# A change to a kernel

A Trainium2 kernel in raw Bass. Each change is traced through the code before it is run; then its result is given, and at the end why.

## The inputs

The reference program's inputs, by name, type and shape:

~~~text
x: float32 [32, 112, 256]
ctx_1024: float32 [32, 375, 256]
mask_1xSxS2_ff0: float32 [1, 112, 375]
g_xattn: float32 [1]
g_ffn: float32 [1]
L0_xattn_kernel_q: float32 [1, 1, 256, 256]
L0_xattn_kernel_k: float32 [1, 1, 256, 256]
L0_xattn_kernel_v: float32 [1, 1, 256, 256]
L0_xattn_bias_q: float32 [256]
L0_xattn_bias_k: float32 [256]
L0_xattn_bias_v: float32 [256]
L0_ffn_q_w: float32 [256, 256]
L0_ffn_q_b: float32 [256]
L0_ffn_k_w: float32 [256, 128]
L0_ffn_k_b: float32 [128]
L0_ffn_v_w: float32 [256, 128]
L0_ffn_v_b: float32 [128]
L0_ffn_o_w: float32 [256, 256]
L0_ffn_o_b: float32 [256]
L0_ffn_router_w: float32 [256, 8]
L0_ffn_router_b: float32 [8]
L0_ffn_w1: float32 [8, 256, 512]
L0_ffn_b1: float32 [8, 512]
L0_ffn_w2: float32 [8, 512, 256]
L0_ffn_b2: float32 [8, 256]
~~~

## The kernel

This version passes the check below. Parts that the changes do not touch are left out, as marked.

~~~python
from contextlib import ExitStack
import concourse.bass as bass
from concourse import mybir
ALU = mybir.AluOpType
ACT = mybir.ActivationFunctionType
AX = mybir.AxisListType
F32 = mybir.dt.float32
F32R = mybir.dt.float32r
BF16 = mybir.dt.bfloat16
U32 = mybir.dt.uint32
I32 = mybir.dt.int32
B, S, D = 32, 112, 256
S2 = 375
S2E = S2 + S2 % 2
KP, KC = 125, 3
DC = D // 128
H, KPH = 16, 8
LAT = H * KPH
STRIPS, SH = 4, 4
E, F = 8, 512
FC = F // 128
T = B * S
TILE = 128
CAP = T + TILE
NT = (2 * T + E * (TILE - 1)) // TILE
NT += -NT % 4
ROW = D + 4
EPS = 1e-5
C_ID = 0
C_TRI = C_ID + 128
C_SELQ = C_TRI + 128
C_DESC = C_SELQ + SH
C_BASE = C_DESC + E
C_P = C_BASE + E
C_TOK = C_P + 1
C_J = C_TOK + B
C_K = C_J + NT
C_N = C_K + T // TILE
def constants():
# ... lines 40 to 43 left out
    c[:, C_TRI:C_TRI + 128] = p[:, None] < p[None, :]
    for j in range(SH):
        c[:, C_SELQ + j] = (p % 32) // KPH == j
    c[:, C_DESC:C_DESC + E] = E - np.arange(E)
# ... lines 48 to 51 left out
    c[:, C_K:C_N] = TILE * np.arange(T // TILE)
    return c
def flamingo_block(nc, A, out):
    with ExitStack() as ctx:
        def sb(name, shape, dt=F32):
            return ctx.enter_context(nc.sbuf_tensor(name, shape, dt))
        def pb(name, shape, dt=F32):
            return ctx.enter_context(nc.psum_tensor(name, shape, dt))
        def sem(name):
            return ctx.enter_context(nc.semaphore(name))
        rows_d = nc.dram_tensor("rows_d", (E * CAP, ROW), F32, kind="Internal").ap()
        y_d = nc.dram_tensor("y_d", (2 * T, D), F32, kind="Internal").ap()
# ... lines 64 to 119 left out
        hsT = sb("hsT", [128, 2, DC, S])
        q_hi = sb("q_hi", [128, S], F32R)
        q_lo = sb("q_lo", [128, S], F32R)
        k_hi = sb("k_hi", [128, S], F32R)
        k_lo = sb("k_lo", [128, S])
        kx_hi = sb("kx_hi", [128, SH, S], F32R)
        kx_lo = sb("kx_lo", [128, SH, S], F32R)
        vx = sb("vx", [S, 2, H, KPH + 1])
        mx = sb("mx", [S, 2, H])
# ... lines 129 to 202 left out
        pa = pb("pa", [128, 2, 512])
        ps = pb("ps", [128, 2, 512])
        pt = pb("pt", [128, 2, 512])
        pm = [pb("pm0", [128, 512]), pb("pm1", [128, 512])]
# ... lines 207 to 252 left out
        s_qkv = sem("s_qkv")
        s_q_hi = sem("s_q_hi")
        s_k_hi = sem("s_k_hi")
        s_kx_hi = sem("s_kx_hi")
        s_q_lo = sem("s_q_lo")
        s_k_lo = sem("s_k_lo")
        s_kx_lo = sem("s_kx_lo")
        s_vx = sem("s_vx")
        s_s0 = sem("s_s0")
        s_s1 = sem("s_s1")
        s_max0 = sem("s_max0")
        s_max1 = sem("s_max1")
        s_sub0 = sem("s_sub0")
        s_sub1 = sem("s_sub1")
# ... lines 267 to 335 left out
        s_dsti = sem("s_dsti")
        s_yb = sem("s_yb")
        s_yt = sem("s_yt")
        s_ysc = [sem("s_ysc0"), sem("s_ysc1")]
        s_td = sem("s_td")
        s_tr = sem("s_tr")
        s_trv = sem("s_trv")
        s_y1 = sem("s_y1")
        s_yin = [sem("s_yin0"), sem("s_yin1"), sem("s_yin2"), sem("s_yin3")]
        s_ysum = sem("s_ysum")
        s_out_d = sem("s_out_d")
        s_started = sem("s_started")
        def pos(n):
            return max(n, 0) if isinstance(n, int) else n
        def held(eng, n):
            return n if isinstance(n, int) else eng.to_reg(n)
        LAST = 5
        P_EXP = SH * S
        SETUP = 14
        def pipeline(eng, iteration):
            def live(i):
                return lambda lag: 0 <= i - lag < B
            lo, hi = LAST + 1, B - 2
            for i in range(-1, lo):
                iteration(i, i % 2, live(i))
            with eng.Fori(lo, hi - 1, 2) as i:
                iteration(i, 0, lambda lag: True)
                iteration(i + 1, 1, lambda lag: True)
            for i in range(hi, B + LAST):
                iteration(i, i % 2, live(i))
        def tile_pipeline(eng, tiles):
            live = lambda t: 0 <= t < NT
            for t in range(-1, 4):
                tiles(t, t % 4, live)
            with eng.Fori(4, NT - 7, 4) as t:
                for k in range(4):
                    tiles(t + k, k, lambda t: True)
            for t in range(NT - 4, NT + 2):
                tiles(t, t % 4, live)
        block = ctx.enter_context(nc.Block())
        @block.sync
        def _(sp):
            nc.sync.dma_start(con[:], A["con"]).then_inc(s_con, 16)
            first = [
                (wk, A["wk"].rearrange("(c p) n -> p c n", p=128)), (wv, A["wv"].rearrange("(c p) n -> p c n", p=128)),
                (bv, A["bv"].partition_broadcast(32)), (gates[:], A["gates"]),
            ]
            rest = [
                (bk[:], A["bk"]), (wq[:], A["wq"].rearrange("(c p) n -> p c n", p=128)), (bq[:], A["bq"]),
                (maskT[:], A["maskT"]), (fq_raw, A["q_w"].rearrange("(c p) n -> p c n", p=128)),
                (fk[:], A["k_w"].rearrange("(c p) n -> p c n", p=128)), (fv[:], A["v_w"].rearrange("(c p) n -> p c n", p=128)),
                (fq_b[:], A["q_b"]), (fk_b[:], A["k_b"]), (fv_b[:], A["v_b"]), (ow[:], A["o_w"][0:LAT, :]), (ob[:], A["ob"]),
                (ob_row[:], A["o_b"].partition_broadcast(S)), (rw[:], A["router_w"].rearrange("(c p) n -> p c n", p=128)),
                (rb[:], A["router_b"].partition_broadcast(S)),
            ]
            assert len(first) == N_FIRST and len(rest) == N_REST
            def load_batch(b, u):
                static = isinstance(b, int)
                sp.wait_ge(s_xn, pos(b - 1))
                nc.sync.dma_start(xb[:, b:b + 1, :] if static else xb[:, bass.ds(b, 1), :],
                                  (A["x"][b:b + 1] if static else A["x"][bass.ds(b, 1)]).rearrange("b p f -> p b f"))\
                    .then_inc(s_xin[u], 16)
                sp.wait_ge(s_ctxT, pos(b - 1))
                nc.sync.dma_start(ctx_in[:, u:u + 1, :, :].rearrange("p o c n -> p o (c n)"),
                                  (A["ctx"][b:b + 1] if static else A["ctx"][bass.ds(b, 1)]).rearrange("b p f -> p b f"))\
                    .then_inc(s_ctx[u], 16)
            load_batch(0, 0)
            for t, src in first:
                nc.sync.dma_start(t, src).then_inc(s_first, 16)
            for t, src in rest:
                nc.sync.dma_start(t, src).then_inc(s_w, 16)
            load_batch(1, 1)
            with sp.Fori(2, B - 1, 2) as b:
                load_batch(b, 0)
                load_batch(b + 1, 1)
            sp.wait_ge(s_zidx, 1)
            for e in range(E // 2):
                r = sp.value_load(zidx[0:1, e:e + 1], min_val=e * CAP, max_val=e * CAP + T)
                nc.sync.dma_start(rows_d[bass.ds(r, TILE), :], zrow[:]).then_inc(s_pad, 16)
            sp.wait_ge(s_table, 2)
            for u in range(2):
                sp.wait_ge(s_scat[u], 16 * B)
            sp.wait_ge(s_pad, 16 * E)
            def load_tile(t, u):
                if not (isinstance(t, int) and t < 4):
                    sp.wait_ge(s_xtT, t - 3)
                    sp.wait_ge(s_dst, t - 3)
                r = sp.value_load(table_r[0:1, t:t + 1] if isinstance(t, int) else table_r[0:1, bass.ds(t, 1)],
                                  min_val=0, max_val=(E - 1) * CAP + T)
                nc.sync.dma_start(xt[:, u, :], rows_d[bass.ds(r, TILE), :]).then_inc(s_xt[u], 16)
            for k in range(4):
                load_tile(k, k)
            with sp.Fori(4, NT - 3, 4) as t:
                for k in range(4):
                    load_tile(t + k, k)
            for u in range(2):
                sp.wait_ge(s_ysc[u], 8 * NT)
            for g in range(B // 2):
                sp.wait_ge(s_ysum, pos(g - 3))
                nc.sync.dma_start(yin[g % 4].rearrange("p (b n) -> p b n", b=2),
                                  y_d[4 * S * g:4 * S * (g + 1), :].rearrange("(b p w) n -> p b (w n)", b=2, w=2))\
                    .then_inc(s_yin[g % 4], 16)
            sp.wait_ge(s_out_d, 16 * (B // 2))
        @block.tensor
        def _(pe):
            mm = nc.tensor.matmul
            pe.wait_ge(s_con, 16)
            def iteration(i, par, live):
                u = lambda lag: (par - lag) % 2
                b = lambda lag: i - lag
                if live(0):
                    pe.wait_ge(s_vp_b, pos(i))
                    pe.wait_ge(s_vp_a, pos(i))
                    pe.wait_ge(s_ctx[u(0)], 8 * (i - u(0) + 2))
                    for d in range(DC):
                        for c in range(KC):
                            last = nc.tensor.transpose(pa[:, d, c * KP:(c + 1) * KP],
                                                       ctx_in[:, u(0), c, d * 128:(d + 1) * 128], ident[0:KP, 0:KP])
                    last.then_inc(s_ctxT, 1)
                def keys_on_partitions(half_):
                    for h in range(8):
                        last = nc.tensor.transpose(pt[0:S, h // SH, (h % SH) * S:(h % SH + 1) * S],
                                                   probs[:, 8 * half_ + h, :], ident[0:S, 0:S])
                    return last
                if live(3):
                    pe.wait_ge(s_exp0, b(3) + 1)
                    pe.wait_ge(s_ao, pos(b(3)))
                    keys_on_partitions(0).then_inc(s_T0, 1)
                if live(4):
                    pe.wait_ge(s_aoT_sb, b(4) + 1)
                    if live(2):
                        pe.wait_ge(s_att, b(2) + 1)
                    else:
                        pe.wait_ge(s_lg, b(4))
                    mm(pm[1][0:S, 0:D], aoT[:, u(4), :], ow[:, :], start=True, stop=True)
                    for m in range(DC):
                        last = mm(pm[1][:, D + m * S:D + (m + 1) * S], ow[:, m * 128:(m + 1) * 128], aoT[:, u(4), :],
                                  start=True, stop=True)
                    last.then_inc(s_mla, 1)
                if isinstance(i, int) and i == 0:
                    pe.wait_ge(s_bv, 8)
                    pe.wait_ge(s_setup, SETUP)
                    pe.wait_ge(s_w, 16 * N_REST)
                if live(2):
                    pe.wait_ge(s_hs, b(2) + 1)
                    if live(4):
                        pe.wait_ge(s_aoT_sb, b(4) + 1)
                    else:
                        pe.wait_ge(s_qpT, pos(i))
                    for d in range(DC):
                        last = nc.tensor.transpose(pm[0][:, d * S:(d + 1) * S], hs[:, u(2), d * 128:(d + 1) * 128],
                                                   ident[0:S, 0:S])
                    last.then_inc(s_hsT, 1)
                def context_keys(m, w, x, start=False, stop=False):
                    for d in range(DC):
                        last = mm(pa[:, m, 0:S2E], w[:, d, m * 128:(m + 1) * 128], x[:, d, :],
                                  start=start and d == 0, stop=stop and d == DC - 1)
                    return last
                if live(0):
                    pe.wait_ge(s_ctx_hi0, i + 1)
                    pe.wait_ge(s_ctx_hi1, i + 1)
                    pe.wait_ge(s_ctx_lo0, i + 1)
                    context_keys(0, wk_hi, ctx_hi, start=True)
                    context_keys(0, wk_lo, ctx_hi)
                    pe.wait_ge(s_ctx_lo1, i + 1)
                    context_keys(0, wk_hi, ctx_lo, stop=True).then_inc(s_kpa, 1)
                if live(2):
                    pe.wait_ge(s_hsT_sb, b(2) + 1)
                    for w, o in ((fq, 0), (fk, S)):
                        for d in range(DC):
                            mm(pm[0][:, o:o + S], w[:, d, :], hsT[:, u(2), d, :], start=d == 0, stop=d == DC - 1)
                    for d in range(DC):
                        last = mm(pm[0][0:S, 2 * S:2 * S + LAT], hsT[:, u(2), d, :], fv[:, d, :],
                                  start=d == 0, stop=d == DC - 1)
                    last.then_inc(s_qkv, 1)
                if live(4):
                    pe.wait_ge(s_mlaT, b(4) + 1)
                    pe.wait_ge(s_row, b(4) + 1)
                    for d in range(DC):
                        last = mm(pm[1][0:S, 0:E], mlaT[:, u(4), d, :], rw[:, d, :], start=d == 0, stop=d == DC - 1)
                    last.then_inc(s_rt, 1)
                if live(3):
                    pe.wait_ge(s_exp1, b(3) + 1)
                    pe.wait_ge(s_pT0, b(3) + 1)
                    keys_on_partitions(1).then_inc(s_T1, 1)
                if live(0):
                    pe.wait_ge(s_xn, i + 1)
                    if live(4):
                        pe.wait_ge(s_lg, b(4) + 1)
                    elif live(2):
                        pe.wait_ge(s_att, b(2) + 1)
                    else:
                        pe.wait_ge(s_xnT_sb, pos(i))
                    for d in range(DC):
                        last = nc.tensor.transpose(pm[1][:, d * S:(d + 1) * S], xn[:, u(0), d * 128:(d + 1) * 128],
                                                   ident[0:S, 0:S])
                    last.then_inc(s_xnT, 1)
                    context_keys(1, wk_hi, ctx_hi, start=True)
                    context_keys(1, wk_lo, ctx_hi)
                    context_keys(1, wk_hi, ctx_lo, stop=True).then_inc(s_kpb, 1)
                def score(k, half_):
                    st = slice(32 * (2 * half_ + k), 32 * (2 * half_ + k) + 32)
                    for q, x in ((q_hi, kx_hi), (q_lo, kx_hi), (q_hi, kx_lo)):
                        last = mm(ps[0:S, k, 0:SH * S], q[st, :], x[st, :, :].rearrange("p j s -> p (j s)"),
                                  start=q is q_hi and x is kx_hi, stop=x is kx_lo)
                    return last
                def weighted(*heads):
                    if live(3):
                        for h in heads:
                            last = mm(pt[0:S, 0, h * (KPH + 1):(h + 1) * (KPH + 1)], pT[:, h, :], vx[:, u(3), h, :],
                                      start=True, stop=True)
                            if h == H - 1:
                                last.then_inc(s_av, 1)
                if live(2):
                    pe.wait_ge(s_kx_hi, b(2) + 1)
                    pe.wait_ge(s_q_lo, b(2) + 1)
                    pe.wait_ge(s_kx_lo, b(2) + 1)
                    pe.wait_ge(s_sub1, pos(b(2)))
                    if live(5):
                        pe.wait_ge(s_run, b(5) + 1)
                    score(0, 0)
                    score(1, 0).then_inc(s_s0, 1)
                if live(3):
                    pe.wait_ge(s_pT1, b(3) + 1)
                weighted(0, 1, 2)
                if live(0):
                    pe.wait_ge(s_xnT_sb, i + 1)
                    if live(2):
                        pe.wait_ge(s_vx, b(2) + 1)
                    else:
                        pe.wait_ge(s_qpT, pos(i))
                for m in range(DC):
                    if live(0):
                        for d in range(DC):
                            last = mm(pm[0][:, m * S:(m + 1) * S], wq[:, d, m * 128:(m + 1) * 128], xnT[:, u(0), d, :],
                                      start=d == 0, stop=d == DC - 1)
                        if m == DC - 1:
                            last.then_inc(s_qp, 1)
                    weighted(3 + m)
                if live(1):
                    pe.wait_ge(s_kpT, b(1) + 1)
                    pe.wait_ge(s_qpT, b(1) + 1)
                    if live(0):
                        pe.wait_ge(s_xnT_sb, i + 1)
                    else:
                        pe.wait_ge(s_lg, b(4) + 1)
                for c in range(KC):
                    if live(1):
                        for d in range(DC):
                            last = mm(pm[1][0:KP, c * S:(c + 1) * S], kpT[:, u(1), d, c * KP:(c + 1) * KP],
                                      qpT[:, u(1), d, :], start=d == 0, stop=d == DC - 1)
                        if c == KC - 1:
                            last.then_inc(s_sc, 1)
                    weighted(5 + c)
                def value(c, d):
                    o = pa[0:KP, c // 2, (c % 2) * D:(c % 2 + 1) * D]
                    if d == 0:
                        mm(o, one[0:32, 0:KP], bv_sum2[:], start=True, stop=False)
                    mm(o, ctx_hi[:, d, c * KP:(c + 1) * KP], wv_hi[:, d, :], start=False, stop=False)
                    mm(o, ctx_hi[:, d, c * KP:(c + 1) * KP], wv_lo[:, d, :], start=False, stop=False)
                    return mm(o, ctx_lo[:, d, c * KP:(c + 1) * KP], wv_hi[:, d, :], start=False, stop=d == DC - 1)
                if live(0):
                    pe.wait_ge(s_kpT0, i + 1)
                for n in range(2 * DC):
                    if live(0):
                        last = value(n // DC, n % DC)
                        if n == 2 * DC - 1:
                            last.then_inc(s_vpa, 1)
                    weighted(8 + n)
                if live(0):
                    pe.wait_ge(s_kpT, i + 1)
                    for d in range(DC):
                        last = value(2, d)
                    last.then_inc(s_vpb, 1)
                if live(1):
                    pe.wait_ge(s_lgT, b(1) + 1)
                    pe.wait_ge(s_vp_a, b(1) + 1)
                    pe.wait_ge(s_vp_b, b(1) + 1)
                for c in range(KC):
                    if live(1):
                        last = mm(pm[1][0:S, 0:D], lgT[:, u(1), c, :], vp[:, u(1), c, :], start=c == 0, stop=c == KC - 1)
                        if c == KC - 1:
                            last.then_inc(s_out, 1)
                    weighted(*((12, 13), (14,), (15,))[c])
                if live(2):
                    pe.wait_ge(s_sub0, b(2) + 1)
                    score(0, 1)
                if live(4):
                    pe.wait_ge(s_oh, b(4) + 1)
                    if not live(2):
                        pe.wait_ge(s_sub1, B)
                        pe.wait_ge(s_run, b(4))
                    mm(ps[:, 1, P_EXP:P_EXP + E], tri[:, :], oh[:, u(4), :], start=True, stop=True)
                    mm(ps[:, 1, P_EXP + E:P_EXP + 2 * E], one[:, :], oh[:, u(4), :], start=True, stop=True)\
                        .then_inc(s_prefix, 1)
                if live(2):
                    score(1, 1).then_inc(s_s1, 1)
                if live(3):
                    pe.wait_ge(s_ao, b(3) + 1)
                    if live(0):
                        pe.wait_ge(s_qpT, i + 1)
                    elif live(2):
                        pe.wait_ge(s_vx, b(2) + 1)
                    else:
                        pe.wait_ge(s_aoT_sb, b(4) + 1)
                    nc.tensor.transpose(pm[0][:, 0:S], ao[:, u(3), :, :].rearrange("p h d -> p (h d)"),
                                        ident[0:S, 0:S]).then_inc(s_aoT, 1)
            pipeline(pe, iteration)
            pe.wait_ge(s_table, 2)
            pe.wait_ge(s_experts, 16 * 6)
            pe.wait_ge(s_run, B)
            def expert(t):
                return pe.value_load(table_e[0:1, t:t + 1] if isinstance(t, int) else table_e[0:1, bass.ds(t, 1)],
                                     min_val=0, max_val=E - 1)
            def tiles(t, par, live):
                v, v1 = par % 2, (par + 1) % 2
                if live(t):
                    e = expert(t)
                    pe.wait_ge(s_xtT_sb, t + 1)
                    pe.wait_ge(s_hb, pos(t - 1))
                    for d in range(DC):
                        last = mm(pa[:, v, :], xtT[:, v, d, :], w1[:, bass.ds(e, 1), d, :].rearrange("p o f -> p (o f)"),
                                  start=d == 0, stop=d == DC - 1)
                    last.then_inc(s_h1, 1)
                if live(t + 1):
                    q1 = (par + 1) % 4
                    pe.wait_ge(s_xt[q1], 4 * (t + 1 - q1) + 16)
                    pe.wait_ge(s_xtT_sb, pos(t))
                    for d in range(DC):
                        last = nc.tensor.transpose(pm[v1][:, d * TILE:(d + 1) * TILE],
                                                   xt[:, q1, d * 128:(d + 1) * 128], ident)
                    last.then_inc(s_xtT, 1)
                if live(t - 2):
                    e2 = expert(t - 2)
                    pe.wait_ge(s_hT_sb, pos(t - 1))
                    pe.wait_ge(s_yb, pos(t - 3))
                    for f in range(FC):
                        last = mm(pt[:, v, 0:D], hT[:, v, f, :], w2[:, bass.ds(e2, 1), f, :].rearrange("p o f -> p (o f)"),
                                  start=f == 0, stop=f == FC - 1)
                    last.then_inc(s_h2, 1)
                if live(t - 1):
                    pe.wait_ge(s_hg, pos(t))
                    pe.wait_ge(s_hT_sb, pos(t - 2))
                    for f in range(FC):
                        last = nc.tensor.transpose(ps[:, v1, f * TILE:(f + 1) * TILE], hg[:, v1, f * 128:(f + 1) * 128],
                                                   ident)
                    last.then_inc(s_hT, 1)
            tile_pipeline(pe, tiles)
        @block.scalar
        def _(act):
            a = nc.scalar.activation
            act.wait_ge(s_first, 16 * N_FIRST)
            a(tanh_g[:], gates[:], ACT.Tanh).then_inc(s_tanh, 1)
            def iteration(i, par, live):
                u = lambda lag: (par - lag) % 2
                b = lambda lag: i - lag
                if live(0):
                    act.wait_ge(s_ctxT, i + 1)
                    a(ctx_hi[:, 0, 0:S2], pa[:, 0, 0:S2], ACT.Copy).then_inc(s_ctx_hi0, 1)
                    a(ctx_hi[:, 1, 0:S2], pa[:, 1, 0:S2], ACT.Copy).then_inc(s_ctx_hi1, 1)
                if isinstance(i, int) and i == 0:
                    act.wait_ge(s_setup, SETUP)
                    act.wait_ge(s_w, 16 * N_REST)
                if isinstance(i, int) and 1 <= i <= 4:
                    k, e = divmod(i - 1, 2)
                    e = slice(e * E // 2, (e + 1) * E // 2)
                    w, src = ((w1, "w1"), (w2, "w2"))[k]
                    nc.scalar.dma_start(w[:, e], A[src][e].rearrange("e (c p) n -> p e c n", p=128)).then_inc(s_experts, 16)
                if isinstance(i, int) and i == 5:
                    nc.scalar.dma_start(b1[:].rearrange("p e f -> p (e f)"), A["b1"].partition_broadcast(128))\
                        .then_inc(s_experts, 16)
                    nc.scalar.dma_start(b2[:].rearrange("p e f -> p (e f)"), A["b2"].partition_broadcast(128))\
                        .then_inc(s_experts, 16)
                if live(3):
                    act.wait_ge(s_T0, b(3) + 1)
                    act.wait_ge(s_av, pos(b(3)))
                    a(pT[:, 0:8, :].rearrange("p (g j) s -> p g (j s)", g=2), pt[0:S, :, 0:SH * S], ACT.Copy)\
                        .then_inc(s_pT0, 1)
                if live(4):
                    act.wait_ge(s_mla, b(4) + 1)
                    for m in range(DC):
                        last = a(mlaT[:, u(4), m, :], pm[1][:, D + m * S:D + (m + 1) * S], ACT.Identity,
                                 bias=ob[:, m:m + 1])
                    last.then_inc(s_mlaT, 1)
                if live(3):
                    act.wait_ge(s_sub1, b(3) + 1)
                    a(probs[:, 8:16, :], probs[:, 8:16, :], ACT.Exp, scale=float(KPH) ** -0.5).then_inc(s_exp1, 1)
                if live(0):
                    act.wait_ge(s_kpa, i + 1)
                    a(kpT[:, u(0), 0, :], pa[:, 0, 0:S2], ACT.Relu, bias=bk[:, 0:1]).then_inc(s_kpT0, 1)
                if live(2):
                    act.wait_ge(s_qkv, b(2) + 1)
                    a(k_hi[:], pm[0][:, S:2 * S], ACT.Identity, bias=fk_b[:, 0:1]).then_inc(s_k_hi, 1)
                    a(q_hi[:], pm[0][:, 0:S], ACT.Identity, bias=fq_b[:, 0:1]).then_inc(s_q_hi, 1)
                if live(4):
                    act.wait_ge(s_nmx, b(4) + 1)
                    a(pe_[:, u(4), :], lg[:, u(4), :], ACT.Exp, bias=nmx[:, u(4), :], scale=1.0,
                      accum_out=zs[:, u(4), :]).then_inc(s_pe, 1)
                if live(2):
                    act.wait_ge(s_k_lo, b(2) + 1)
                    a(vx[:, u(2), :, 0:KPH], pm[0][0:S, 2 * S:2 * S + LAT].rearrange("p (h d) -> p h d", h=H),
                      ACT.Copy).then_inc(s_vx, 1)
                if live(3):
                    act.wait_ge(s_T1, b(3) + 1)
                    a(pT[:, 8:16, :].rearrange("p (g j) s -> p g (j s)", g=2), pt[0:S, :, 0:SH * S], ACT.Copy)\
                        .then_inc(s_pT1, 1)
                if live(0):
                    act.wait_ge(s_kpb, i + 1)
                    a(kpT[:, u(0), 1, :], pa[:, 1, 0:S2], ACT.Relu, bias=bk[:, 1:2]).then_inc(s_kpT, 1)
                    act.wait_ge(s_qp, i + 1)
                    for m in range(DC):
                        last = a(qpT[:, u(0), m, :], pm[0][:, m * S:(m + 1) * S], ACT.Relu, bias=bq16[:, m:m + 1],
                                 scale=float(D) ** -0.5)
                    last.then_inc(s_qpT, 1)
                if live(2):
                    act.wait_ge(s_sub0, b(2) + 1)
                    a(probs[:, 0:8, :], probs[:, 0:8, :], ACT.Exp, scale=float(KPH) ** -0.5).then_inc(s_exp0, 1)
                if live(0):
                    act.wait_ge(s_vpa, i + 1)
                    a(vp[:, u(0), 0:2, :].rearrange("p c n -> p (c n)"), pa[0:KP, 0, :], ACT.Relu).then_inc(s_vp_a, 1)
                if live(0):
                    act.wait_ge(s_vpb, i + 1)
                    a(vp[:, u(0), 2, :], pa[0:KP, 1, 0:D], ACT.Relu).then_inc(s_vp_b, 1)
                if live(1):
                    act.wait_ge(s_out, b(1) + 1)
                    act.wait_ge(s_x2, pos(b(1) - 1))
                    a(att[:, u(1), :], pm[1][0:S, 0:D], ACT.Relu).then_inc(s_att, 1)
                if live(3):
                    act.wait_ge(s_aoT, b(3) + 1)
                    a(aoT[:, u(3), :], pm[0][:, 0:S], ACT.Identity, bias=fv_b[:, 0:1]).then_inc(s_aoT_sb, 1)
            pipeline(act, iteration)
            act.wait_ge(s_zidx, 1)
            for e in range(E // 2, E):
                r = act.value_load(zidx[0:1, e:e + 1], min_val=e * CAP, max_val=e * CAP + T)
                nc.scalar.dma_start(rows_d[bass.ds(r, TILE), :], zrow[:]).then_inc(s_pad, 16)
            def tiles(t, par, live):
                v, v1 = par % 2, (par + 1) % 2
                if live(t):
                    act.wait_ge(s_hb, t + 1)
                    act.wait_ge(s_hT, pos(t - 1))
                    a(hg[:, v, :], hb[:, v, :], ACT.Gelu).then_inc(s_hg, 1)
                if live(t - 1):
                    act.wait_ge(s_hT, pos(t))
                    act.wait_ge(s_h2, pos(t - 2))
                    a(hT[:, v1, :, :].rearrange("p f s -> p (f s)"), ps[:, v1, :], ACT.Copy).then_inc(s_hT_sb, 1)
            tile_pipeline(act, tiles)
            for g in range(B // 2):
                act.wait_ge(s_ysum, g + 1)
                nc.scalar.dma_start(out[2 * g:2 * g + 2].rearrange("b p n -> p b n"), xb[:, 2 * g:2 * g + 2, :])\
                    .then_inc(s_out_d, 16)
        @block.vector
        def _(dve):
            v = nc.vector
            v.memset(vx[:], 1.0).then_inc(s_setup, 1)
            v.memset(one[:], 1.0).then_inc(s_setup, 1)
            v.memset(zrow[:], 0.0).then_inc(s_setup, 1)
            v.memset(eps[:], EPS).then_inc(s_setup, 1)
            v.memset(half[:], -0.5).then_inc(s_setup, 1)
            dve.wait_ge(s_con, 16)
            v.memset(ones8[:], 1.0).then_inc(s_started, 1)
            v.tensor_scalar(ctx_hi[:, :, S2:S2E], con[:, 0:DC].unsqueeze(2), 0.0, None, ALU.mult).then_inc(s_setup, 1)
            v.tensor_scalar(ctx_lo[:, :, S2:S2E], con[:, 0:DC].unsqueeze(2), 0.0, None, ALU.mult).then_inc(s_setup, 1)
            v.tensor_copy(tri[:], con[0:S, C_TRI:C_TRI + 128]).then_inc(s_setup, 1)
            v.tensor_copy(run[:, 1, :], con[:, C_BASE:C_BASE + E]).then_inc(s_setup, 1)
            dve.wait_ge(s_first, 16 * N_FIRST)
            v.tensor_copy(wk_hi[:], wk)
            v.tensor_copy(wv_hi[:], wv).then_inc(s_whi, 1)
            v.tensor_copy(bv_parts[0], bv).then_inc(s_bv, 1)
            dve.wait_ge(s_bv, 1)
            v.tensor_tensor(bv_rest[0], bv, bv_parts[0], ALU.subtract).then_inc(s_bv, 1)
            v.tensor_scalar(bv_sum[0], bv_parts[0], con[0:32, 0:1], None, ALU.mult).then_inc(s_bv, 1)
            dve.wait_ge(s_bv, 3)
            v.tensor_copy(bv_parts[1], bv_rest[0]).then_inc(s_bv, 1)
            dve.wait_ge(s_bv, 4)
            v.tensor_tensor(bv_rest[1], bv_rest[0], bv_parts[1], ALU.subtract).then_inc(s_bv, 1)
            v.scalar_tensor_tensor(out=bv_sum[1], in0=bv_parts[1], scalar=con[0:32, 1:2], in1=bv_sum[0],
                                   op0=ALU.mult, op1=ALU.add).then_inc(s_bv, 1)
            dve.wait_ge(s_bv, 6)
            v.tensor_copy(bv_parts[2], bv_rest[1]).then_inc(s_bv, 1)
            dve.wait_ge(s_bv, 7)
            v.scalar_tensor_tensor(out=bv_sum[2], in0=bv_parts[2], scalar=con[0:32, 2:3], in1=bv_sum[1],
                                   op0=ALU.mult, op1=ALU.add).then_inc(s_bv, 1)
            dve.wait_ge(s_whi, 1)
            v.tensor_tensor(wk_lo[:], wk, wk_hi[:].bitcast(F32), ALU.subtract).then_inc(s_setup, 1)
            v.tensor_tensor(wv_lo[:], wv, wv_hi[:].bitcast(F32), ALU.subtract).then_inc(s_setup, 1)
            dve.wait_ge(s_tanh, 1)
            v.tensor_scalar(moe_g[:], tanh_g[:, 1:2], 0.3, None, ALU.mult).then_inc(s_moeg, 1)
            dve.wait_ge(s_w, 16 * N_REST)
            v.tensor_copy(fq[:].rearrange("p c (h k) -> p c h k", h=H),
                          fq_raw.rearrange("p c (h k) -> p c h k", k=D // H)[:, :, :, 0:KPH]).then_inc(s_setup, 1)
            v.tensor_scalar(bq16[:], bq[:], float(D) ** -0.5, None, ALU.mult).then_inc(s_setup, 1)
            dve.wait_ge(s_setup, SETUP - 1)
            dve.wait_ge(s_moeg, 1)
            v.memset(zrow[:, D + 1:D + 2], float(2 * T)).then_inc(s_setup, 1)
            def at(t, b):
                return t[:, b:b + 1, :] if isinstance(b, int) else t[:, bass.ds(b, 1), :]
            def flat(ap):
                return ap.rearrange("p o n -> p (o n)")
            def iteration(i, par, live):
                u = lambda lag: (par - lag) % 2
# ... lines 836 to 845 left out
                if live(3):
                    dve.wait_ge(s_max1, b(3) + 1)
                    dve.wait_ge(s_T1, pos(b(3)))
                    v.tensor_tensor(probs[:, 8:16, :].rearrange("p (g j) t -> p g j t", g=2),
                                    ps[0:S, :, 0:SH * S].rearrange("p g (j t) -> p g j t", j=SH),
                                    mx[:, u(3), 8:16].rearrange("p (g j) -> p g j", g=2).unsqueeze(3)
                                    .broadcast_to([S, 2, SH, S]), ALU.subtract).then_inc(s_sub1, 1)
                if live(4):
                    if not (isinstance(i, int) and b(4) < 2):
                        dve.wait_ge(s_scat[u(4)], 16 * (b(4) - u(4)))
                    dve.wait_ge(s_mla, b(4) + 1)
# ... lines 857 to 877 left out
                if live(2):
                    own = con[:, C_SELQ:C_SELQ + SH].unsqueeze(2).broadcast_to([128, SH, S])
                    dve.wait_ge(s_k_hi, b(2) + 1)
                    v.tensor_tensor(kx_hi[:], k_hi[:].bitcast(F32).unsqueeze(1).broadcast_to([128, SH, S]), own,
                                    ALU.mult).then_inc(s_kx_hi, 1)
                    dve.wait_ge(s_q_hi, b(2) + 1)
                    v.scalar_tensor_tensor(out=q_lo[:], in0=pm[0][:, 0:S], scalar=fq_b[:, 0:1], in1=q_hi[:].bitcast(F32),
                                           op0=ALU.add, op1=ALU.subtract).then_inc(s_q_lo, 1)
                    v.scalar_tensor_tensor(out=k_lo[:], in0=pm[0][:, S:2 * S], scalar=fk_b[:, 0:1],
                                           in1=k_hi[:].bitcast(F32), op0=ALU.add, op1=ALU.subtract).then_inc(s_k_lo, 1)
                    dve.wait_ge(s_k_lo, b(2) + 1)
                    v.tensor_tensor(kx_lo[:], k_lo[:].unsqueeze(1).broadcast_to([128, SH, S]), own,
                                    ALU.mult).then_inc(s_kx_lo, 1)
                if live(4):
                    dve.wait_ge(s_lg, b(4) + 1)
                    v.tensor_reduce(nmx[:, w, :], lg[:, w, :], AX.X, ALU.max, negate=True).then_inc(s_nmx, 1)
                if live(2):
                    dve.wait_ge(s_hs, b(2) + 1)
# ... lines 896 to 926 left out
                if live(2):
                    dve.wait_ge(s_s0, b(2) + 1)
                    v.tensor_reduce(mx[:, u(2), 0:8], ps[0:S, :, 0:SH * S].rearrange("p g (j t) -> p g j t", j=SH),
                                    AX.X, ALU.max).then_inc(s_max0, 1)
                    dve.wait_ge(s_max0, b(2) + 1)
                    dve.wait_ge(s_T0, pos(b(2)))
                    v.tensor_tensor(probs[:, 0:8, :].rearrange("p (g j) t -> p g j t", g=2),
                                    ps[0:S, :, 0:SH * S].rearrange("p g (j t) -> p g j t", j=SH),
                                    mx[:, u(2), 0:8].rearrange("p (g j) -> p g j", g=2).unsqueeze(3)
                                    .broadcast_to([S, 2, SH, S]), ALU.subtract).then_inc(s_sub0, 1)
                if live(1):
                    dve.wait_ge(s_sc, b(1) + 1)
# ... lines 939 to 982 left out
                if live(2):
                    dve.wait_ge(s_s1, b(2) + 1)
                    v.tensor_reduce(mx[:, u(2), 8:16], ps[0:S, :, 0:SH * S].rearrange("p g (j t) -> p g j t", j=SH),
                                    AX.X, ALU.max).then_inc(s_max1, 1)
                if live(4):
                    w, old = u(4), u(5)
                    dve.wait_ge(s_prefix, b(4) + 1)
                    dve.wait_ge(s_run, pos(b(4)))
                    v.tensor_tensor(place[:, w, :], ps[0:S, 1, P_EXP:P_EXP + E], run[0:S, old, :], ALU.add).then_inc(s_place, 1)
                    v.tensor_tensor(run[:, w, :], ps[:, 1, P_EXP + E:P_EXP + 2 * E], run[:, old, :], ALU.add).then_inc(s_run, 1)
                if live(1):
                    dve.wait_ge(s_rstd2, b(1) + 1)
# ... lines 995 to 1009 left out
            J = con[:, C_J:C_J + NT]
# ... lines 1011 to 1039 left out
            def tiles(t, par, live):
                v0, v1 = par % 2, (par + 1) % 2
                col = lambda x, k: x[:, k:k + 1] if isinstance(k, int) else x[:, bass.ds(k, 1)]
                def expert(k):
                    return dve.value_load(table_e[0:1, k:k + 1] if isinstance(k, int) else table_e[0:1, bass.ds(k, 1)],
                                          min_val=0, max_val=E - 1)
                if live(t):
# ... lines 1047 to 1053 left out
                if live(t - 2):
                    e2 = expert(t - 2)
                    dve.wait_ge(s_h2, pos(t - 1))
                    v.tensor_tensor(yb[:, v0, :], pt[:, v0, 0:D], flat(b2[:, bass.ds(e2, 1), :]), ALU.add).then_inc(s_yb, 1)
                    if not (isinstance(t, int) and t < 4):
                        dve.wait_ge(s_ysc[v0], 8 * (t - 2 - v0))
                    v.tensor_copy(dst_i[:, v0, :], dst[:, v0, :]).then_inc(s_dsti, 1)
# ... lines 1061 to 1080 left out
        def _(pool):
# ... lines 1082 to 1107 left out
            def tiles(t, par, live):
                v0 = par % 2
                if live(t - 2):
                    n0 = held(pool, t - 1)
                    pool.wait_ge(s_started, 1)
                    pool.wait_ge(s_dsti, n0)
                    pool.wait_ge(s_yt, n0)
                    g.indirect_dma_start(y_d[:, :], bass.IndirectOffsetOnAxis(ap=dst_i[:, v0, 0:1], axis=0),
                                         yt[:, v0, :], None, bounds_check=2 * T - 1,
                                         oob_is_err=False).then_inc(s_ysc[v0], 16)
            tile_pipeline(pool, tiles)
N_FIRST = 4
N_REST = 15
def kernel(**inputs):
# ... lines 1122 to 1124 left out
    def col(a, n=None):
        return a.reshape(-1, 128).T
    q_b = inputs["L0_ffn_q_b"].reshape(H, D // H)[:, :KPH].reshape(LAT)
    arrays = {
# ... lines 1129 to 1144 left out
    arrays = {k: np.ascontiguousarray(a) for k, a in arrays.items()}
    nc = bacc.Bacc("TRN2", target_bir_lowering=False, num_devices=1)
    aps = {k: nc.dram_tensor(f"in_{k}", a.shape, F32, kind="ExternalInput").ap() for k, a in arrays.items()}
    out = nc.dram_tensor("out_0", (B, S, D), F32, kind="ExternalOutput").ap()
    flamingo_block(nc, aps, out)
    r = run_bass_kernel_spmd(nc, [{f"in_{k}": a for k, a in arrays.items()}], core_ids=[0])
    return r.results[0]["out_0"]
~~~

## The check

Each version is built for the chip and then run in the instruction-level simulator with its race detector on. The run must end, and the outputs must be finite and agree with the reference within bounds. A version can fail by a data race, a semaphore race, a deadlock, NaN or inf, wrong values, a read of memory that it has not written, or a refusal by the build. The simulator fills memory that was never written with NaN and refuses most reads of bytes that still belong to an earlier tile.

## Change 1, to the kernel above

~~~diff
--- before.py
+++ after.py
@@ -533,12 +533,10 @@
                     context_keys(1, wk_hi, ctx_hi, start=True)
                     context_keys(1, wk_lo, ctx_hi)
                     context_keys(1, wk_hi, ctx_lo, stop=True).then_inc(s_kpb, 1)
-                def score(k, half_):
+                def score(k, half_, q, x, start=False, stop=False):
                     st = slice(32 * (2 * half_ + k), 32 * (2 * half_ + k) + 32)
-                    for q, x in ((q_hi, kx_hi), (q_lo, kx_hi), (q_hi, kx_lo)):
-                        last = mm(ps[0:S, k, 0:SH * S], q[st, :], x[st, :, :].rearrange("p j s -> p (j s)"),
-                                  start=q is q_hi and x is kx_hi, stop=x is kx_lo)
-                    return last
+                    return mm(ps[0:S, k, 0:SH * S], q[st, :], x[st, :, :].rearrange("p j s -> p (j s)"),
+                              start=start, stop=stop)
                 def weighted(*heads):
                     if live(3):
                         for h in heads:
@@ -547,14 +545,20 @@
                             if h == H - 1:
                                 last.then_inc(s_av, 1)
                 if live(2):
+                    pe.wait_ge(s_q_hi, b(2) + 1)
                     pe.wait_ge(s_kx_hi, b(2) + 1)
-                    pe.wait_ge(s_q_lo, b(2) + 1)
-                    pe.wait_ge(s_kx_lo, b(2) + 1)
                     pe.wait_ge(s_sub1, pos(b(2)))
                     if live(5):
                         pe.wait_ge(s_run, b(5) + 1)
-                    score(0, 0)
-                    score(1, 0).then_inc(s_s0, 1)
+                    for k in range(2):
+                        score(k, 0, q_hi, kx_hi, start=True)
+                    pe.wait_ge(s_q_lo, b(2) + 1)
+                    for k in range(2):
+                        score(k, 0, q_lo, kx_hi)
+                    pe.wait_ge(s_kx_lo, b(2) + 1)
+                    for k in range(2):
+                        last = score(k, 0, q_hi, kx_lo, stop=True)
+                    last.then_inc(s_s0, 1)
                 if live(3):
                     pe.wait_ge(s_pT1, b(3) + 1)
                 weighted(0, 1, 2)
@@ -619,7 +623,9 @@
                     weighted(*((12, 13), (14,), (15,))[c])
                 if live(2):
                     pe.wait_ge(s_sub0, b(2) + 1)
-                    score(0, 1)
+                    score(0, 1, q_hi, kx_hi, start=True)
+                    score(0, 1, q_lo, kx_hi)
+                    score(0, 1, q_hi, kx_lo, stop=True)
                 if live(4):
                     pe.wait_ge(s_oh, b(4) + 1)
                     if not live(2):
@@ -629,7 +635,9 @@
                     mm(ps[:, 1, P_EXP + E:P_EXP + 2 * E], one[:, :], oh[:, u(4), :], start=True, stop=True)\
                         .then_inc(s_prefix, 1)
                 if live(2):
-                    score(1, 1).then_inc(s_s1, 1)
+                    score(1, 1, q_hi, kx_hi, start=True)
+                    score(1, 1, q_lo, kx_hi)
+                    score(1, 1, q_hi, kx_lo, stop=True).then_inc(s_s1, 1)
                 if live(3):
                     pe.wait_ge(s_ao, b(3) + 1)
                     if live(0):
~~~

### Trace

**Step 1. Hunks in order.**
- Hunk 1: `score` becomes one matmul with explicit `q, x, start, stop`. It touches `ps[0:S, k, 0:SH * S]`, `q_hi`, `q_lo`, `kx_hi`, `kx_lo`.
- Hunk 2: for half 0 a wait on `s_q_hi` is added. The waits on `s_q_lo` and `s_kx_lo` move between matmuls, the two k groups are interleaved, and `s_s0` rides on the sixth matmul.
- Hunk 3: `score(0, 1)` is written out as three calls.
- Hunk 4: `score(1, 1)` is written out as three calls, with `s_s1` on the third.

**Step 2. Shapes and banks.** `ps` is `[128, 2, 512]` in F32, so one k slice is 2048 bytes, exactly one bank. A score writes 4·112 = 448 columns (1792 bytes) on 112 partitions. For half 0, k=0 gives `st` = 0..31 and k=1 gives 32..63. For half 1 they are 64..95 and 96..127. The operand slices and dtypes are those of the old three-fold loop, and nothing new reaches the PE in kind.

**Step 3. Do two open groups destroy each other?** Half 0 now issues: k=0 start, k=1 start, k=0 middle, k=1 middle, k=0 stop, k=1 stop. The Trainium skill's PSUM page says a start clears the written-bits over the whole 2 KiB bank of its output on the quadrants written, and nothing in another bank. The k=1 start clears bits in bank 1 of `ps`. Bank 0 keeps its bits, so the `q_lo` and `kx_lo` matmuls with k=0 add. The same holds with k swapped. Nothing else starts in either bank between the six: the next PE code is `weighted(0, 1, 2)`, which writes `pt`. Each bank gets start once, neither once, stop once.

**Step 4. Row tiles.** The matmuls of k=0 sit on rows 0..31 and those of k=1 on rows 32..63, and alternating them could let them overlap in the array. The hazard named for row tiles is two of them writing one bank × quadrant at once. Here row tile 0 writes only bank 0 and row tile 32 only bank 1, so overlapping them has no shared bank. In half 1, bank 0 gets rows 64..95, and `pe.wait_ge(s_sub0, b(2) + 1)` stands in front. That wait follows `s_s0`, which all half-0 matmuls precede.

**Step 5. Who writes what the first pair reads?** The first two matmuls read `q_hi` and `kx_hi`. ACT writes `a(q_hi[:], ...).then_inc(s_q_hi, 1)` once per batch, and DVE writes `kx_hi` with `.then_inc(s_kx_hi, 1)`. At i=2, b(2)=0 and PE waits for 1 on both. At i=16 the value is 15 on both. At i=33, the last with live(2), b(2)=31 and the value is 32. Formerly `q_hi` was ordered only through `s_q_lo`, whose producer waits on `s_q_hi`. With that wait moved later, the new direct wait carries the order.

**Step 6. The middle and last pairs.** `q_lo` is read after `pe.wait_ge(s_q_lo, b(2) + 1)`, and `kx_lo` after `pe.wait_ge(s_kx_lo, b(2) + 1)`. Both come before their first reader. Half 1 reads all four tensors later in the same iteration, behind all four waits in PE program order.

**Step 7. Is `ps` still being read when the earlier first pair writes?** The old code stood behind `s_kx_lo`, a late DVE point, and now only `s_kx_hi` has passed. Readers of the previous contents on DVE, besides max0 of batch b−1, which DVE waits for through `s_max0` before sub0:
- sub0 of batch b−1 came an iteration earlier. The PE had already waited for it with `s_sub0` before half 1.
- max1 of b−1 is waited for by DVE before sub1 through `s_max1`. Sub1 is covered by `pe.wait_ge(s_sub1, pos(b(2)))`. At i=3 that is 1, the count after batch 0, and at i=2 the value is 0 with no earlier batch.
- `place` and `run` of batch i−5 read bank 1 at columns 448..463. `pe.wait_ge(s_run, b(5) + 1)` covers `run`. At i=5 it asks for 1. At i=4 no prefix has been issued yet. `place` has its own semaphore, `s_place`, which the PE does not wait on.

Does the weaker wait expose `place`? It is issued on DVE before `run`, which is waited for. ScalarE and VectorE queues are strict FIFO, and `kx_hi` of iteration i, also waited for, lies further on, behind sub1. No reader depended on `s_kx_lo` alone. ACT touches `ps` only in `tiles`.

**Step 8. Bank conflict with the DVE work now running alongside.** While the first pair runs, DVE may be doing `q_lo` and `k_lo`, which read `pm[0]`, and kx_lo, which reads SBUF. The score writes `ps`, another bank. The next PE write to `pm[0]` is the `wq` group (or, in the drain, the `ao` transpose). Both come after `s_q_lo` and `s_kx_lo` on the PE; kx_lo is issued after a wait on `s_k_lo`, so both reads of `pm[0]` have ended. ACT's `vx` read is still covered by `s_vx` on the `wq` path. In the drain, the `live(2)` branch waits on `s_vx` too.

**Step 9. Overwriting the operands for the next batch.** ACT writes the next `k_hi` and `q_hi` after `s_qkv` b+2. The PE issues that matmul in iteration i+1, after `score(1, 1, q_hi, kx_lo, stop=True)`. Matmuls complete in program order. The next `kx_hi` waits on `s_k_hi`, and `q_lo` on `s_q_hi`, so both sit behind that as well.

**Step 10. Completion of half 0.** DVE's `s_s0` reader takes both banks. The increment is on k=1's stop matmul, the last of six, and k=0's stop is issued just before it. In-order completion of matmuls makes one increment sufficient. The count stays one per batch, so max0 at b+1 is met exactly.

**Step 11. Can the new wait block?** ACT reaches `q_hi` after `s_qkv` b+1, which the PE has issued earlier in the same iteration. Between them ACT issues only `k_hi`. Its earlier waits, among them `s_sub1` for b(3) and `s_kpa`, were also upstream before. DVE's kx_hi → q_lo → k_lo → kx_lo chain needs only ACT's two increments and no score result. `s_q_lo` already implied `s_q_hi`, so the set of dependencies of `s_s0` has not grown and no cycle appears. `s_q_hi` has one incrementing instruction, on one engine, and is never cleared.

**Step 12. Hunks 3 and 4.** Half 1 bank 0 gets start, middle, stop. The two prefix matmuls then start in bank 1 at columns 448..463, and `score(1, 1, q_hi, kx_hi, start=True)` clears bits but not the prefix data. Its two followers add only to columns 0..447. This order of instructions equals the old one, as does the order of the three products. No old two-argument call of `score` remains in the tensor block. The loop name `k` shadows nothing used in `iteration`.

**Step 13. Left-out lines.** Parts of the DVE iteration are unseen. Those after the lo operations could already overlap score matmuls before the change, and those before kx_hi are ordered ahead of it in the queue.

**Step 14. Weighing.** No fault was found. The riskiest new access is the early read of `q_hi` by `score(k, 0, q_hi, kx_hi, start=True)` and its early write of `ps`. The read is closed by `pe.wait_ge(s_q_hi, b(2) + 1)`, the write by the `s_sub1` and `s_run` waits that stay in front. The forecast is that the version passes, with the same sums in the same order.

Verdict before the run: it passes the check (chance of passing: 96 in 100).

### Result

The version passed the check.

## Why change 1 passed

A near version failed with a data race:

~~~text
RaceCondition: Single-core race (core 0)
READ(q_hi) without proper synchronization with prior op WRITE(q_hi) which is Activation instruction #25, but this READ is only synchronized with Activation instructions through #24.
Prior Instruction I-2934 : ACT Activation out=[dt.float32r@q_hi_set:[[112, 128], [1, 112]]] in=[dt.float32@pm0_set:[[512, 128], [1, 112]], dt.float32@fq_b_set:[[1, 128], [1, 1]], 1, 0] func=ActivationFunctionType.Identity  update:S[s_q_hi]++1
[cut]
~~~

From that version to this one:

~~~diff
--- before.py
+++ after.py
@@ -546,4 +546,5 @@
                                 last.then_inc(s_av, 1)
                 if live(2):
+                    pe.wait_ge(s_q_hi, b(2) + 1)
                     pe.wait_ge(s_kx_hi, b(2) + 1)
                     pe.wait_ge(s_sub1, pos(b(2)))
~~~

The riskiest point is the first pair, `score(k, 0, q_hi, kx_hi, start=True)`, which now runs before the wait on `s_q_lo`. In the kernel before the change, that wait stood ahead of every score. It covered `q_hi` because DVE waits on `s_q_hi` before it writes `q_lo`.

`s_kx_hi` cannot replace it. DVE computes `kx_hi` after waiting only on `s_k_hi`, and ACT issues `k_hi` first and `q_hi` second. A PE that has seen `s_kx_hi` therefore knows only that `k_hi` is finished.

The near version differs only by lacking `pe.wait_ge(s_q_hi, b(2) + 1)`. Its message reports a READ of `q_hi` synchronized with Activation instructions "only" through #24, while the write is #25. Instruction #24 is likely the `k_hi` activation, and the reader is likely the first score matmul; the printed message names neither. The present version waits directly on the increment attached to the `q_hi` activation.

The deciding rule comes from the message and the code: a wait covers a producer up to the instruction it implies, not the next one on that queue. The interleaved groups hold because k=0 and k=1 use different banks, and the PSUM page confines a start's clearing to its own bank.

The trace in hindsight. The forecast was right. Step 5 decided it: `q_hi` "was ordered only through `s_q_lo`", and the new direct wait takes over, which the near version's message confirms. One word of Step 5 is too strong: the old wait on `s_kx_lo` also covered `q_hi`, because DVE passes its wait on `s_q_hi` before it issues `kx_lo`. Both waits moved behind the first pair, so the step's conclusion stands. 

The pass settles, for the checker, the doubts about `place`, about `pm[0]` being read alongside the scores, and about a blocking cycle. On the chip none of these was run. Step 13 rested on left-out DVE lines, and Step 7 on queue order for `place`, whose semaphore the PE does not wait on.

To carry over. When waits are moved between matmuls so that an early one starts sooner, list each operand of that matmul and find a remaining wait that implies its own producer. A wait implying only the instruction issued just before that producer on the same engine does not cover it.
